# A change to a kernel

A Trainium2 kernel in raw Bass. Each change is traced through the code before it is run; then its result is given, and at the end why.

## The inputs

From the reference program:

~~~python
kernel_name = 'mk_seq_postln_d2_jaxref_r8_bf52e7'
~~~

The reference program's inputs, by name, type and shape:

~~~text
L0_attn_x: float32 [1, 2048, 128]
L0_attn_W_DKV: float32 [128, 32]
L0_attn_W_UK: float32 [32, 128]
L0_attn_W_UV: float32 [32, 128]
L0_attn_W_UQ: float32 [128, 128]
L0_attn_W_O: float32 [128, 128]
L0_ffn_weight_fp8: float32 [128, 128]
L0_ffn_bias: float32 [128]
L0_ffn_input_scale: float32 [1]
L0_ffn_weight_scale: float32 [1]
L1_attn_gamma: float32 [128]
L1_attn_beta: float32 [128]
L1_attn_W_proj: float32 [128, 128]
L1_attn_b_proj: float32 [128]
L1_attn_W_fc: float32 [128, 128]
L1_attn_b_fc: float32 [128]
L1_attn_W_bc: float32 [128, 128]
L1_attn_b_bc: float32 [128]
L1_attn_W_x1: float32 [128, 96]
L1_attn_b_x1: float32 [96]
L1_attn_W_dt1: float32 [64, 128]
L1_attn_b_dt1: float32 [128]
L1_attn_A_log1: float32 [128, 16]
L1_attn_D1: float32 [128]
L1_attn_W_x2: float32 [128, 96]
L1_attn_b_x2: float32 [96]
L1_attn_W_dt2: float32 [64, 128]
L1_attn_b_dt2: float32 [128]
L1_attn_A_log2: float32 [128, 16]
L1_attn_D2: float32 [128]
L1_ffn_Wqkv: float32 [6, 128, 3072]
L1_ffn_q_scale: float32 [6, 64]
L1_ffn_k_scale: float32 [6, 64]
L1_ffn_Wo: float32 [6, 1024, 128]
L1_ffn_ln_g: float32 [6, 128]
L1_ffn_ln_b: float32 [6, 128]
L1_ffn_W1: float32 [6, 128, 682]
L1_ffn_b1: float32 [6, 682]
L1_ffn_W2: float32 [6, 341, 128]
L1_ffn_b2: float32 [6, 128]
~~~

## The kernel

This version passes the check below. Parts that the changes do not touch are left out, as marked.

~~~python
from collections import namedtuple
from contextlib import ExitStack
import concourse.bass as bass
from concourse import mybir
ALU = mybir.AluOpType
ACT = mybir.ActivationFunctionType
AX = mybir.AxisListType
F32 = mybir.dt.float32
BF16 = mybir.dt.bfloat16
U32 = mybir.dt.uint32
P = 128
T = 2048
TILES = T // P
CH = 512
CHUNKS = T // CH
BASE = 8
def need(eng, counter, count):
    eng.wait_ge(counter, count + BASE)
# ... lines 19 to 66 left out
class Common:
    def __init__(self, nc, ctx):
        def sb(name, shape, dt=F32):
            return ctx.enter_context(nc.sbuf_tensor(name, shape, dt))
        self.xa = sb("xa", [P, T + 1])
        self.xb = sb("xb", [P, T + 1])
        self.ident = sb("ident", [P, P])
# ... lines 74 to 81 left out
        self.ps = ctx.enter_context(nc.psum_tensor("ps", [P, 8, CH], F32))
# ... lines 83 to 122 left out
A_SCALE = AD ** -0.5
# ... lines 124 to 130 left out
        def sb(name, shape, dt=F32):
            return ctx.enter_context(nc.sbuf_tensor("ap_" + name, shape, dt))
# ... lines 133 to 220 left out
CROWS = 32 + VW
CAUSAL_COUNTERS = ("vs_ready p1_scored p1_maxed m_neg m_a m_b m_c m_d m_turned m_kept s_done exped attended "
                   "ctx_left ctx_turned ctx_sum ctx_done")
def causal_phase(nc, c, m, q_stack, k_stack, mask_qk, mask_kq, ahead):
    with ExitStack() as ctx:
        def sb(name, shape, dt=F32):
            return ctx.enter_context(nc.sbuf_tensor("ac_" + name, shape, dt))
# ... lines 228 to 233 left out
        NM = sb("NM", [P, 4, 2])
# ... lines 235 to 246 left out
        o_bank = c.ps[:, 7, CH // 2:CH // 2 + 4 * CROWS]
# ... lines 248 to 274 left out
        def _(pe):
# ... lines 276 to 312 left out
            def attend(it, st, j):
                u, b = STEPS[st]
                n = units_before(st) + j
                need(pe, s.exped, it * STEP_UNITS + n + 2)
                if j == 0:
                    need(pe, s.ctx_left, it * len(STEPS) + st)
                    if st % CHUNKS == 0:
                        need(pe, s.vs_ready, it * 2 + u + 1)
                    if b == 0:
                        for h in range(2):
                            pe.matmul(c.ps[64 + 32 * h:64 + 32 * h + VW, 6, :], ZERO[:, 0:VW], ZERO[:, :],
                                      start=True, stop=False, skip_group_check=True)
                for e in range(2):
                    q0 = max(0, j + e - 4 * b) * P
                    for h in range(2):
                        row = 64 * e + 32 * h
                        mm = pe.matmul(c.ps[row:row + VW, 6, q0:CH], VS[:, u, j + e, h * VW:(h + 1) * VW],
                                       PT[:, (n + e) % 4, h, q0:CH], start=(j == 0 and q0 == 0),
                                       stop=j == UNITS[b] - 2, skip_group_check=True)
                mm.then_inc(s.attended, 1)
# ... lines 333 to 369 left out
        def _(act):
# ... lines 371 to 376 left out
            with act.Fori(0, PAIRS // 2) as it:
                for st, (u, b) in enumerate(STEPS):
                    for j in range(UNITS[b]):
# ... lines 380 to 383 left out
                        act.activation(PT[:, n % 4, :, q0:CH], c.ps[:, 2 * (n % 2):2 * (n % 2) + 2, q0:CH], ACT.Exp,
                                       scale=A_SCALE).then_inc(s.exped, 1)
# ... lines 386 to 449 left out
        def sb(name, shape, dt=F32):
            return ctx.enter_context(nc.sbuf_tensor("qz_" + name, shape, dt))
# ... lines 452 to 575 left out
def ssm_weights(nc, ctx, loaded, t):
    def sb(name, shape, dt=F32):
        return ctx.enter_context(nc.sbuf_tensor("sm_" + name, shape, dt))
# ... lines 579 to 583 left out
    VEC = sb("VEC", [P, 9])
# ... lines 585 to 602 left out
    before = ["mean1", "var1", "proj", "fc0", "fc1", "dt0", "dt1", "dl0", "dl1", "bc0", "bc1"]
# ... lines 604 to 609 left out
def ssm_phase(nc, c, x3, w):
    with ExitStack() as ctx:
        def sb(name, shape, dt=F32):
            return ctx.enter_context(nc.sbuf_tensor("sm_" + name, shape, dt))
        WP, WU, WX, WBC, WDT, VEC, BX, BBC, AL, SEL = w.tensors
# ... lines 615 to 622 left out
        VB = sb("VB", [P, 2, CH])
        VA = sb("VA", [P, 2, CH])
# ... lines 625 to 643 left out
        use = pre_uses()
        B_BANK, C_BANK, DA_BANK = (0, 1), (2, 3), (4, 5)
        y_bank, pre = c.ps[:, 6, :], c.ps[:, 7, :]
# ... lines 647 to 650 left out
        def _(pool):
# ... lines 652 to 663 left out
            def gate(b):
# ... lines 665 to 723 left out
        def _(pe):
# ... lines 725 to 773 left out
            def gather(g):
# ... lines 775 to 780 left out
                pe.matmul(y_bank, c.ident[:, :], HC[:, g % 4, :], start=False, stop=i == UNITS_SSM - 1,
                          skip_group_check=True).then_inc(s.y_acc, 1)
# ... lines 783 to 824 left out
        def _(act):
            act.wait_ge(w.loaded, 16 * len(w.loads))
            act.preload_act_table_set("natural_log_exp_and_others")
            act.activation(AL[:, :, :], AL[:, :, :], ACT.Exp).then_inc(s.alog, 1)
            act.wait_ge(s.alog, 1)
            act.activation(AL[:, :, :], AL[:, :, :], ACT.Copy, scale=-1.0).then_inc(s.alog, 1)
# ... lines 831 to 836 left out
            def root1(b):
                filled("var1", b)
                act.activation(RS1[:, :], pre, ACT.Ln, bias=c.eps6[:, 0:1]).then_inc(s.pre_left, 1)
                reach(act, s.pre_left, use["var1", b] + 1)
                act.activation(RS1[:, :], RS1[:, :], ACT.Exp, scale=-0.5).then_inc(s.rs1, 1)
            def affine(b):
                reach(act, s.scaled1, b + 1)
                act.activation(XN[:, :], CEN1[:, :], ACT.Identity, scale=VEC[:, 0:1], bias=VEC[:, 1:2]).then_inc(s.affined, 1)
            def keep_proj(b):
                filled("proj", b)
                act.activation(PJ[:, :], pre, ACT.Identity, bias=VEC[:, 2:3]).then_inc(s.pre_left, 1)
                reach(act, s.pre_left, use["proj", b] + 1)
                act.activation(SA[:, :], PJ[:, :], ACT.Abs).then_inc(s.pkept, 1)
            def sigmoid_exp(b):
                reach(act, s.pkept, b + 1)
                act.activation(SA[:, :], SA[:, :], ACT.Exp, scale=-1.0).then_inc(s.sig_e, 1)
            def sigmoid_log(b):
                reach(act, s.sig_e, b + 1)
                act.activation(SA[:, :], SA[:, :], ACT.Ln, bias=1.0).then_inc(s.sig_l, 1)
            def sigmoid(b):
                reach(act, s.sig_s, b + 1)
                act.activation(SG[:, :], SA[:, :], ACT.Exp).then_inc(s.sig_done, 1)
            def keep_v(b, part, k):
                filled(("fc%d", "dl%d")[part] % k, b)
                act.activation(VB[:, k, :], pre, ACT.Identity,
                               bias=VEC[:, 3 + part + 3 * k:4 + part + 3 * k]).then_inc(s.pre_left, 1)
            def soft_abs(b, part):
                reach(act, s.pre_left, use[("fc1", "dl1")[part], b] + 1)
                act.activation(VA[:, :, :], VB[:, :, :], ACT.Abs).then_inc(s.vabs, 1)
            def soft_exp(b, part):
                reach(act, s.vabs, 2 * b + part + 1)
                act.activation(VA[:, :, :], VA[:, :, :], ACT.Exp, scale=-1.0).then_inc(s.vexp, 1)
            def soft_log(b, part):
                reach(act, s.vexp, 2 * b + part + 1)
                act.activation(VA[:, :, :], VA[:, :, :], ACT.Ln, bias=1.0).then_inc(s.vlog, 1)
            def keep_rank(b, k):
                filled("dt%d" % k, b)
                act.activation(DT[:, k, :], pre[0:DT_RANK, :], ACT.Identity, bias=BX[:, k:k + 1]).then_inc(s.pre_left, 1)
                reach(act, s.pre_left, use["dt%d" % k, b] + 1)
                act.sem_inc(s.dtkept, 1)
            def keep_states(b, k):
                filled("bc%d" % k, b)
                act.activation(BCF[:, k, :], pre[0:3 * BC, :], ACT.Identity, bias=BBC[:, k:k + 1]).then_inc(s.pre_left, 1)
# ... lines 880 to 882 left out
            def root2(b):
                filled("var2", b)
                act.activation(RS2[:, :], pre, ACT.Ln, bias=c.eps5[:, 0:1]).then_inc(s.pre_left, 1)
                reach(act, s.pre_left, use["var2", b] + 1)
                act.activation(RS2[:, :], RS2[:, :], ACT.Exp, scale=-0.5).then_inc(s.rs2, 1)
            def keep_b(g):
                reach(act, s.b_done, g + 1)
                reach(act, s.dbu_done, g - 2)
                act.activation(BS[:, g % 3, :], c.ps[:, B_BANK[g % 2], :], ACT.Copy).then_inc(s.bs_done, 1)
            def decay(g):
# ... lines 893 to 897 left out
                act.activation(c.ps[:, DA_BANK[g % 2], :], DL[:, b % 2, k, :], ACT.Exp, scale=AL[:, k, n:n + 1]).then_inc(s.da_done, 1)
# ... lines 899 to 971 left out
        def _(dve):
# ... lines 973 to 981 left out
            def softplus_in(b):
                reach(dve, s.vlog, 2 * b + 1)
                dve.scalar_tensor_tensor(U[:, :, :], VB[:, :, :], 0.0, VA[:, :, :], ALU.max, ALU.add).then_inc(s.soft, 1)
            def softplus_step(b):
                reach(dve, s.vlog, 2 * b + 2)
                dve.scalar_tensor_tensor(DL[:, b % 2, :, :], VB[:, :, :], 0.0, VA[:, :, :], ALU.max, ALU.add).then_inc(s.soft, 1)
# ... lines 988 to 1000 left out
            def gated(b):
                reach(dve, s.y_acc, UNITS_SSM * (b + 1))
                reach(dve, s.gate, b + 1)
                dve.tensor_tensor(ACC[:, :], y_bank, Z[:, b % 2, :], ALU.mult).then_inc(s.gated, 1)
            def total(b):
                reach(dve, s.gated, b + 1)
                dve.scalar_tensor_tensor(ACC[:, :], xa(b), 2.0, ACC[:, :], ALU.mult, ALU.add).then_inc(s.total, 1)
# ... lines 1008 to 1012 left out
            def scan(g):
# ... lines 1014 to 1018 left out
                dve.tensor_tensor_scan(HS[:, g % 6, :], c.ps[:, DA_BANK[g % 2], :], DBU[:, g % 3, :], HL[:, i:i + 1],
                                       ALU.mult, ALU.add).then_inc(s.scanned, 1)
            def times_c(g):
# ... lines 1022 to 1025 left out
                dve.tensor_tensor(HC[:, g % 4, :], c.ps[:, C_BANK[g % 2], :], HS[:, g % 6, :], ALU.mult).then_inc(s.hc_done, 1)
# ... lines 1027 to 1064 left out
LAYERS = 6
HEADS = 16
DH = 64
INNER = HEADS * DH
WIN = 32
HALF = 64
SPAN = WIN + HALF
KEYS = P + WIN
# ... lines 1073 to 1090 stand in the diff
    def sb(name, shape, dt=F32):
        return ctx.enter_context(nc.sbuf_tensor("lo_" + name, shape, dt))
    ROPE = sb("ROPE", [P, TILES, 4 * DH])
    MASK = sb("MASK", [P, TILES + 1, 2 * SPAN], BF16)
    KFAC = sb("KFAC", [P, 1])
    return Early((ROPE, MASK, KFAC), [(ROPE[:, :, :], rope), (MASK[:, :, :], mask), (KFAC[:, :], kfac)], loaded)
def local_phase(nc, c, wqkv, q_scale, k_scale, wo, ln_g, ln_b, w1, b1, w2, b2, tables):
    with ExitStack() as ctx:
        def sb(name, shape, dt=F32):
            return ctx.enter_context(nc.sbuf_tensor("lo_" + name, shape, dt))
# ... lines 1101 to 1105 left out
        VEC = sb("VEC", [P, 3])
        QS = sb("QS", [P, 2, 4 * DH])
        TAB = sb("TAB", [P, 2, 4, GD])
        ROPE, MASK, KFAC = tables.tensors
        XS = sb("XS", [P, 2, P])
        SQ = sb("SQ", [P, 2, 2 * GD])
# ... lines 1112 to 1130 stand in the diff
        VE = sb("VE", [P, 4])
        RV = sb("RV", [P, 4])
        DIAG = sb("DIAG", [P, 4, P])
# ... lines 1134 to 1138 left out
        d = Counters(nc, ctx, "lod_", "wq0 wq1 wq2 wq3 wv0 wv1 wv2 wv3 wo ffn vec qs xs0 xs1 shifted win0 win1 win2 win3")
        qk_slices = (d.wq0, d.wq1, d.wq2, d.wq3)
        v_slices = (d.wv0, d.wv1, d.wv2, d.wv3)
# ... lines 1142 to 1155 stand in the diff
            for k in range(1, ALL_CHUNKS):
                chunk(k, (k - 1, (k - 1) % CHUNKS, ((k - 1) // CHUNKS + 1) * (16 * N_FFN)))
        LAST = (ALL_CHUNKS - 1, CHUNKS - 1, LAYERS * 16 * N_FFN)
        def within(G):
            return not isinstance(G, int) or 0 <= G < ALL_GROUPS
        block = ctx.enter_context(nc.Block())
        @block.sync
        def _(sp):
            def load_qs(l):
                if l > 0:
                    need(sp, s.tab_ready, TILES * (l - 1))
                for part, src in enumerate((q_scale, k_scale)):
                    row = QS[:, l % 2, :]
                    sp.dma_start(row[:, part * DH:(part + 1) * DH], src[bass.ds(l, 1), :].broadcast_to([P, DH])).then_inc(d.qs, 16)
                    for h in range(2):
                        o = (2 + part) * DH + h * (DH // 2)
                        sp.dma_start(row[:, o:o + DH // 2],
                                     src[bass.ds(l, 1), (1 - h) * (DH // 2):(2 - h) * (DH // 2)]
                                     .broadcast_to([P, DH // 2])).then_inc(d.qs, 16)
            def load_qk(l, g):
                need(sp, s.qk_done, 64 * l - 3 + g)
                src = wqkv[bass.ds(l, 1), :, 0:2 * INNER].rearrange("a p (b n) -> p (a b) n", b=2)
                sp.dma_start(W[:, g, 0:2 * GD].rearrange("p (b n) -> p b n", b=2),
                             src[:, :, GD * g:GD * (g + 1)]).then_inc(qk_slices[g], 16)
            def load_v(l, g):
                src = wqkv[bass.ds(l, 1), :, 2 * INNER + GD * g:2 * INNER + GD * (g + 1)].rearrange("a p n -> p (a n)")
                sp.dma_start(W[:, g, 2 * GD:3 * GD], src).then_inc(v_slices[g], 16)
            def load_wo(l):
                need(sp, s.projected, TILES * l)
                sp.dma_start(WO[:, :, :], wo[bass.ds(l, 1), :, :].rearrange("a (k p) n -> p (a k) n", p=P)).then_inc(d.wo, 16)
# ... lines 1186 to 1196 left out
            def stage(m, l, j):
                need(sp, s.ffn_done, l * CHUNKS + j // 4 - 3)
                for rows, first in ((slice(0, 64), 1), (slice(64, P), 0)):
                    sp.dma_start(XS[rows, j % 2, :], c.xa[rows, (j % TILES) * P + first:(j % TILES) * P + first + P]).then_inc(staged[j % 2], 16)
            def shift(k, ch):
                need(sp, s.resid, k * 4 + 4)
                need(sp, s.ln_centered, k)
                for rows, first in ((slice(0, 64), 1), (slice(64, P), 0)):
                    sp.dma_start(XS2[rows, :], c.xb[rows, ch * CH + first:ch * CH + first + CH]).then_inc(d.shifted, 16)
            def window(n, j, g):
# ... lines 1207 to 1209 left out
                sp.dma_start(VA[WIN:SPAN, par, g, :, :], VT[0:HALF, g, :, :]).then_inc(windows[g], 16)
                sp.dma_start(VB[0:SPAN, par, g, :, :], VT[WIN:P, g, :, :]).then_inc(windows[g], 16)
                need(sp, s.attended, G - 3)
                sp.dma_start(VA[0:WIN, 1 - par, g, :, :], VT[P - WIN:P, g, :, :]).then_inc(windows[g], 16)
            def layer(l, first=False, last=False):
                for j in range(TILES):
                    n = l * TILES + j
                    for g in range(GROUPS):
                        window(n, j, g)
                        if not last and j * 4 + g >= 58 and j * 4 + g < 62:
# ... lines 1220 to 1230 stand in the diff
                        if g == 3 and not (last and j >= TILES - 2):
                            stage(n + 2, l, j + 2)
            for m in range(2):
# ... lines 1234 to 1242 left out
            for l in range(LAYERS):
                layer(l, first=l == 0, last=l == LAYERS - 1)
            shift(ALL_CHUNKS - 1, CHUNKS - 1)
        @block.gpsimd
        def _(pool):
# ... lines 1248 to 1254 stand in the diff
            def keep_prev(G, g):
                need(pool, s.scored, G - 3)
                pool.tensor_tensor(QKB[:, g, 2:4, 0:WIN], QKB[:, g, 2:4, P:KEYS],
                                   KFAC[:, :].unsqueeze(2).to_broadcast([P, 2, WIN]), ALU.mult).then_inc(s.kprev, 1)
# ... lines 1259 to 1269 stand in the diff
                    need(pool, s.roped, m * 4 - 4)
                t = (k % CHUNKS) * 4 + j
                row = ROPE[:, bass.ds(t, 1), part * DH:(part + 1) * DH].to_broadcast([P, GH, DH])
                qs = QS[:, bass.ds((k // CHUNKS) % 2, 1), part * DH:(part + 1) * DH].to_broadcast([P, GH, DH])
# ... lines 1274 to 1276 left out
            def piece(p, ffn):
                k, fch, load = ffn
                if p == VAR:
                    need(pool, s.ln_eps, k + 1)
                    pool.tensor_tensor(RV[:, :], VE[:, :], MHALF[:, 0:1].to_broadcast([P, 4]), ALU.pow).then_inc(s.ln_rstd, 1)
                    need(pool, s.ln_rstd, k + 1)
                    need(pool, s.ln_spread, k)
                    pool.tensor_tensor(DIAG[:, :, :], c.ident[:, :].unsqueeze(1).to_broadcast([P, 4, P]),
                                       RV[:, :].unsqueeze(2).to_broadcast([P, 4, P]), ALU.mult).then_inc(s.ln_diag, 1)
                if p == SPREAD:
                    pool.wait_ge(d.ffn, load)
                    need(pool, s.normed, k + 1)
                    pool.tensor_tensor(XN[:, :], XN[:, :], VEC[:, 0:1].to_broadcast([P, CH]), ALU.mult).then_inc(s.graded, 1)
                    need(pool, s.graded, k + 1)
                    pool.tensor_tensor(XN[:, :], XN[:, :], VEC[:, 1:2].to_broadcast([P, CH]), ALU.add).then_inc(s.affined, 1)
# ... lines 1292 to 1301 stand in the diff
                if within(4 * (n + ahead)):
                    table(n + ahead, k + (j + ahead) // 4, (j + ahead) % 4, (g + 2) % 4)
                if ffn is not None and p < PIECES:
                    piece(p, ffn)
# ... lines 1306 to 1309 left out
            def first():
                for at in range(-12, 0):
                    step(-1, at // 4 + 4, at % 4)
            chunks(pool, chunk, first)
            for p in range(PIECES):
                piece(p, LAST)
        @block.tensor
# ... lines 1317 to 1342 stand in the diff
                pe.wait_ge(staged[j % 2], (2 * k + j // 2) * 32 + 32)
                need(pe, s.roped, G - 1)
                pe.matmul(c.ps[:, QK_B[par], :], XS[:, j % 2, :], W[:, g, 0:2 * GD], start=True, stop=True).then_inc(s.qk_done, 1)
            def turn(G, par):
                need(pe, s.scaled, G + 1)
                need(pe, s.qk_kept, G)
                for b in range(4):
# ... lines 1350 to 1363 stand in the diff
            def score(G, g, t):
                need(pe, s.qk_kept, G + 1)
                need(pe, s.exped, G)
# ... lines 1367 to 1369 left out
                for i in range(2):
                    for b in range(2):
                        for h in range(2):
                            m = pe.matmul(s_bank[HALF * b:HALF * (b + 1), h, i * SPAN:(i + 1) * SPAN],
                                          QKB[64 * h:64 * h + 64, g, i, WIN + HALF * b:WIN + HALF * (b + 1)],
                                          QKB[64 * h:64 * h + 64, g, 2 + i, HALF * b:HALF * b + SPAN],
                                          start=False, stop=True, skip_group_check=True)
                m.then_inc(s.scored, 1)
# ... lines 1378 to 1408 stand in the diff
                    need(pe, s.ln_squared, k + 1)
                    for i in range(4):
                        m = pe.matmul(f_bank[:, i:i + 1], c.ln_sq[:, i * P:(i + 1) * P], c.avg[:, 0:1],
                                      start=i == 0, stop=True, skip_group_check=True)
                    m.then_inc(s.ln_var, 1)
                if p == SPREAD:
                    need(pe, s.ln_diag, k + 1)
                    pe.matmul(f_bank, ONES[:, :], DIAG[:, :, :].rearrange("p a b -> p (a b)"),
# ... lines 1417 to 1430 stand in the diff
            def step(k, j, g, p=None, ffn=None):
                n = k * 4 + j
                G = n * 4 + g
                if within(G + 4):
                    proj_v(G + 4, n + 1, g, (j + 1) % 2, (k + (j + 1) // 4) // CHUNKS if j == 3 else None)
                if within(G + 7):
# ... lines 1437 to 1456 stand in the diff
                        step(k, j, g, 4 * j + g, ffn)
            def first():
# ... lines 1459 to 1481 stand in the diff
                act.activation(SQ[:, par, :], c.ps[:, QK_B[par], :], ACT.Square).then_inc(s.squared, 1)
            def pt_keep(G, par):
# ... lines 1484 to 1495 stand in the diff
                act.activation(QKB[:, g, :, WIN:KEYS], c.ps[:, T_B, :].rearrange("p (b t) -> p b t", b=4), ACT.Copy).then_inc(s.qk_kept, 1)
            def piece(p, ffn):
                k, fch, load = ffn
                if p == MEAN:
# ... lines 1500 to 1502 left out
                if p in GATE:
# ... lines 1504 to 1509 left out
                    act.activation(GT[0:w, j, :], f_bank[0:w, :], ACT.Identity, bias=B1[0:w, 1, j:j + 1]).then_inc(s.gate_kept, 1)
                if p == GATE[-1]:
                    need(act, s.gate_kept, k * 3 + 3)
                    act.activation(GT[:, 0:2, :], GT[:, 0:2, :], ACT.Gelu)
                    act.activation(GT[0:w, 2, :], GT[0:w, 2, :], ACT.Gelu).then_inc(s.gelud, 1)
                    act.preload_act_table_set("natural_log_exp_and_others")
# ... lines 1516 to 1533 stand in the diff
                for j in range(4):
                    for g in range(GROUPS):
                        step(k, j, g, 4 * j + g, ffn)
            def first():
                act.preload_act_table_set("natural_log_exp_and_others")
# ... lines 1539 to 1556 stand in the diff
                dve.tensor_scalar(SSM[:, par, :], SS[:, par, :], 1e-24, None, ALU.max).then_inc(s.clamped, 1)
            def v_keep(G, n, g):
                need(dve, s.v_done, G + 1)
                if not isinstance(n, int) or n > 0:
                    dve.wait_ge(windows[g], n * 48)
                dve.tensor_copy(VT[:, g, :, 0:DH], v_bank.rearrange("p (h e) -> p h e", h=GH)).then_inc(s.v_kept, 1)
# ... lines 1563 to 1570 left out
            def rope_cos(G, par, slot):
                need(dve, s.turned, G - 1)
                dve.tensor_tensor(TB[:, par, :], c.ps[:, QK_B[par], :], TAB[:, slot, 0:2, :].rearrange("p q d -> p (q d)"),
                                  ALU.mult).then_inc(s.roped, 1)
            def sums(G, par):
                need(dve, s.squared, G + 1)
                dve.tensor_reduce(SS[:, par, :], SQ[:, par, :].rearrange("p (h e) -> p h e", e=DH), AX.X,
# ... lines 1578 to 1584 stand in the diff
            def residual(n, t):
                need(dve, s.projected, n + 1)
                dve.tensor_tensor(c.xb[:, bass.ds(t * P + 1, P)], y_bank, c.xa[:, bass.ds(t * P + 1, P)],
                                  ALU.add).then_inc(s.resid, 1)
            def piece(p, ffn):
                k, fch, load = ffn
                if p == MEAN:
                    need(dve, s.ln_mean, k + 1)
                    need(dve, s.ln_squared, k)
                    dve.tensor_tensor(c.ln_cen[:, :], XS2[:, :], f_bank, ALU.subtract).then_inc(s.ln_centered, 1)
                if p == VAR:
                    need(dve, s.ln_var, k + 1)
                    need(dve, s.ln_rstd, k)
                    dve.tensor_scalar(VE[:, :], f_bank[:, 0:4], 1e-5, None, ALU.add).then_inc(s.ln_eps, 1)
                if p == SPREAD:
                    need(dve, s.ln_spread, k + 1)
                    need(dve, s.val, k * 3)
                    dve.tensor_tensor(XN[:, :], c.ln_cen[:, :], f_bank, ALU.mult).then_inc(s.normed, 1)
                if p in VAL:
# ... lines 1604 to 1610 left out
                    dve.scalar_tensor_tensor(H[0:w, j, :], f_bank[0:w, :], B1[0:w, 0, j:j + 1], GT[0:w, j, :],
                                             ALU.add, ALU.mult).then_inc(s.gated, 1)
                if p == DOWN:
# ... lines 1614 to 1616 left out
                    dve.scalar_tensor_tensor(c.xa[:, bass.ds(fch * CH + 1, CH)], f_bank, VEC[:, 2:3],
                                             c.xb[:, bass.ds(fch * CH + 1, CH)], ALU.add, ALU.add).then_inc(s.ffn_done, 1)
            def step(k, j, g, p=None, ffn=None):
                n = k * 4 + j
                G = n * 4 + g
                if within(G + 5):
                    clamp(G + 5, (g + 1) % 2)
                if within(G + 6):
# ... lines 1625 to 1639 stand in the diff
                    m = j + (g + 7) // 4
                    rope_sin(G + 7, n + (g + 7) // 4, (g + 1) % 2, m % 2)
            def chunk(k, ffn):
                for j in range(4):
                    for g in range(GROUPS):
                        step(k, j, g, 4 * j + g, ffn)
            def first():
# ... lines 1647 to 1652 stand in the diff
    with ExitStack() as ctx:
        s = Counters(nc, ctx, "st_", LN_NAMES + " summed turned kept stored")
        y_tok = ctx.enter_context(nc.sbuf_tensor("y_tok", [P, TILES, P], F32))
        start_counters(nc, [s.ln_mean, s.ln_centered, s.ln_squared, s.ln_var, s.ln_sd, s.ln_rstd, s.ln_done])
# ... lines 1657 to 1682 left out
        def _(dve):
            for b in range(CHUNKS):
                dve.tensor_tensor(x(b), x3[:, CH * b:CH * (b + 1)], y(b), ALU.add).then_inc(s.summed, 1)
# ... lines 1686 to 1715 left out
def constants():
# ... lines 1717 to 1725 left out
    scale = base[None, :] ** power[:, None]
    both = lambda a: np.concatenate([a, a], -1)
# ... lines 1728 to 1760 left out
~~~

## The check

Each version is built for the chip and then run in the instruction-level simulator with its race detector on. The run must end, and the outputs must be finite and agree with the reference within bounds. A version can fail by a data race, a semaphore race, a deadlock, NaN or inf, wrong values, a read of memory that it has not written, or a refusal by the build. The simulator fills memory that was never written with NaN and refuses most reads of bytes that still belong to an earlier tile.

## Change 1, to the kernel above

~~~diff
--- before.py
+++ after.py
@@ -1073,18 +1073,17 @@
 GROUPS = 4
 GH = HEADS // GROUPS
 GD = GH * DH
-VCOLS = DH + 1
 HID = 341
 HPART = [(0, 128), (128, 128), (256, HID - 256)]
 ALL_TILES = LAYERS * TILES
 ALL_GROUPS = ALL_TILES * GROUPS
 ALL_CHUNKS = LAYERS * CHUNKS
 LN_SCALE = 2.0 ** 16
-SHIFT, MEAN, VAR, SPREAD, GATE, VAL, DOWN = 0, 2, 3, 4, (5, 6, 7), (9, 10, 11), 12
-PIECES = 13
+MEAN, VAR, SPREAD, GATE, VAL, DOWN = 3, 4, 5, (6, 7, 8), (10, 11, 12), 13
+PIECES = 14
 LOCAL_COUNTERS = ("tab_ready qk_done v_done squared v_kept summed roped clamped norm_log norm_a "
                   "scaled rotated kprev turned qk_kept scored maxed exped p_turned pt_kept "
-                  "attended recipd o_kept o_turned ot_kept projected resid graded affined gelud gate "
+                  "biased totaled recipd p_scaled attended ot_kept projected resid graded affined gelud gate "
                   "val gated down ffn_done gate_kept ln_mean ln_centered ln_squared ln_var "
                   "ln_eps ln_rstd normed ln_diag ln_spread")
 def local_tables(nc, ctx, loaded, rope, mask, kfac):
@@ -1112,19 +1111,20 @@
         SS = sb("SS", [P, 2, 2 * GH])
         SSM = sb("SSM", [P, 2, 2 * GH])
         LG = sb("LG", [P, 2, 2 * GH])
-        A = sb("A", [P, 2, 2 * GH])
+        A = sb("A", [P, 4, 2 * GH])
         MHALF = sb("MHALF", [P, 1])
         TB = sb("TB", [P, 2, 2 * GD])
         RB = sb("RB", [P, 2, 2 * GD])
         QKB = sb("QKB", [P, GROUPS, 4, KEYS])
-        VT = sb("VT", [P, GROUPS, GH, VCOLS])
-        VA = sb("VA", [P, 2, GROUPS, GH, VCOLS])
-        VB = sb("VB", [P, 2, GROUPS, GH, VCOLS])
+        VT = sb("VT", [P, GROUPS, GH, DH])
+        VA = sb("VA", [P, 2, GROUPS, GH, DH])
+        VB = sb("VB", [P, 2, GROUPS, GH, DH])
         NM = sb("NM", [P, 2, GH])
         PR = sb("PR", [P, 2, GH, SPAN])
-        RI = sb("RI", [P, GH])
+        NB = sb("NB", [P, 2, GH])
+        TOTAL = sb("TOTAL", [P, GH])
+        RI = sb("RI", [P, 2, GH])
         PTS = sb("PTS", [P, 2, GH * P])
-        ON = sb("ON", [P, 2, GD])
         OTS = sb("OTS", [P, INNER // P, P])
         XS2 = sb("XS2", [P, CH])
         XN = sb("XN", [P, CH])
@@ -1142,14 +1142,13 @@
         staged = (d.xs0, d.xs1)
         windows = (d.win0, d.win1, d.win2, d.win3)
         N_FFN = 6 + 6
-        QK_B, T_B, S_B, V_B, PT_B, O_B = (0, 1), 2, 3, 5, 6, 7
+        QK_B, T_B, S_B, V_B, PT_B, F_B = (0, 1), 2, 3, 5, 6, 7
         s_bank = c.ps[:, S_B:S_B + 2, 0:2 * SPAN]
         v_bank = c.ps[:, V_B, 0:GD]
-        y_bank = c.ps[:, V_B, 0:P]
+        y_bank = c.ps[:, S_B, CH - P:CH]
         pt_bank = c.ps[0:SPAN, PT_B, :]
-        f_bank = c.ps[:, O_B, :]
-        o_bank = c.ps[:, O_B, 0:GH * VCOLS].rearrange("p (h e) -> p h e", h=GH)
-        ot_bank = c.ps[:, V_B, 0:GD]
+        f_bank = c.ps[:, F_B, :]
+        ot_bank = c.ps[:, V_B, GD:2 * GD].rearrange("p (i t) -> p i t", i=2)
         def chunks(eng, chunk, first):
             first()
             chunk(0, None)
@@ -1220,11 +1219,11 @@
                             load_qk(l + 1, j * 4 + g - 58)
                         if not last and j == TILES - 1:
                             load_v(l + 1, g)
-                        if j % 4 == 1 and g == 0 and not (first and j == 1):
+                        if j % 4 == 1 and g == 1 and not (first and j == 1):
                             shift(l * CHUNKS + j // 4 - 1, (j // 4 - 1) % CHUNKS)
-                        if not first and j == 1 and g == 1:
+                        if not first and j == 1 and g == 2:
                             load_wo(l)
-                        if not first and j == 4 and g == 3:
+                        if not first and j == 5 and g == 0:
                             load_ffn(l)
                         if not last and j == 8 and g == 1:
                             load_qs(l + 1)
@@ -1248,7 +1247,6 @@
             pool.memset(MHALF[:, :], -0.5)
             pool.memset(ONES[:, :], 1.0)
             pool.memset(VA[:, :, :, :, :], 0.0)
-            pool.memset(VT[:, :, :, DH:VCOLS], 1.0)
             pool.memset(QKB[:, :, :, :], 0.0).then_inc(d.vec, 1)
             pool.wait_ge(tables.loaded, 48)
             pool.wait_ge(d.vec, 1)
@@ -1259,11 +1257,19 @@
             def rotate(G, par):
                 need(pool, s.roped, G + 1)
                 pool.tensor_tensor(TB[:, par, :], TB[:, par, :], RB[:, par, :], ALU.add).then_inc(s.rotated, 1)
-            def scale(G, par):
+            def scale(G, par, g):
                 need(pool, s.rotated, G + 1)
                 need(pool, s.norm_a, G + 1)
-                tb = TB[:, par, :].rearrange("p (h e) -> p h e", e=DH)
-                pool.tensor_tensor(tb, tb, A[:, par, :].unsqueeze(2).to_broadcast([P, 2 * GH, DH]), ALU.mult).then_inc(s.scaled, 1)
+                tb = TB[:, par, GD:2 * GD].rearrange("p (h e) -> p h e", e=DH)
+                pool.tensor_tensor(tb, tb, A[:, g, GH:2 * GH].unsqueeze(2).to_broadcast([P, GH, DH]), ALU.mult).then_inc(s.scaled, 1)
+            def bias(G, par, g):
+                need(pool, s.maxed, G + 1)
+                need(pool, s.exped, G - 1)
+                pool.tensor_tensor(NB[:, par, :], NM[:, par, :], A[:, g, 0:GH], ALU.mult).then_inc(s.biased, 1)
+            def weight(G, par):
+                need(pool, s.recipd, G + 1)
+                pool.tensor_tensor(PR[:, par, :, :], PR[:, par, :, :], RI[:, par, :].unsqueeze(2).to_broadcast([P, GH, SPAN]),
+                                   ALU.mult).then_inc(s.p_scaled, 1)
             def table(m, k, j, part):
                 if part == 0:
                     pool.wait_ge(d.qs, (k // CHUNKS) * 96 + 96)
@@ -1292,10 +1298,14 @@
             def step(k, j, g, p=None, ffn=None):
                 n = k * 4 + j
                 G = n * 4 + g
+                if within(G + 2):
+                    bias(G + 2, g % 2, (g + 2) % 4)
+                if within(G + 1):
+                    weight(G + 1, (g + 1) % 2)
                 if within(G + 5):
                     keep_prev(G + 5, (g + 1) % 4)
                 if within(G + 4):
-                    scale(G + 4, g % 2)
+                    scale(G + 4, g % 2, g)
                 if within(G + 5):
                     rotate(G + 5, (g + 1) % 2)
                 ahead = 3 if g >= 2 else 2
@@ -1317,26 +1327,18 @@
         def _(pe):
             pe.wait_ge(tables.loaded, 48)
             pe.wait_ge(d.vec, 1)
-            def attend(G, n, par, g, slot, p, ffn):
+            def attend(G, n, par, g, slot):
                 need(pe, s.pt_kept, G + 1)
+                need(pe, s.ot_kept, G)
                 pe.wait_ge(windows[g], n * 48 + 48)
-                if ffn is not None:
-                    piece_left(p, ffn)
-                for h in range(GH):
+                for i in range(2):
                     for b, v in enumerate((VA, VB)):
-                        m = pe.matmul(c.ps[HALF * b:HALF * (b + 1), O_B, h * VCOLS:(h + 1) * VCOLS],
-                                      PTS[0:SPAN, par, h * P + HALF * b:h * P + HALF * (b + 1)],
-                                      v[0:SPAN, slot, g, h, :], start=True, stop=True, skip_group_check=True)
+                        for a in range(2):
+                            h = 2 * i + a
+                            m = pe.matmul(ot_bank[DH * a:DH * (a + 1), i, HALF * b:HALF * (b + 1)], v[0:SPAN, slot, g, h, :],
+                                          PTS[0:SPAN, par, h * P + HALF * b:h * P + HALF * (b + 1)],
+                                          start=True, stop=True, skip_group_check=True)
                 m.then_inc(s.attended, 1)
-            def turn_out(G, par):
-                if isinstance(G, int) and G >= ALL_GROUPS - 4:
-                    need(pe, s.ot_kept, G)
-                    need(pe, s.resid, G // 4)
-                need(pe, s.o_kept, G + 1)
-                need(pe, s.v_kept, min(G + 5, ALL_GROUPS) if isinstance(G, int) else G + 5)
-                for b in range(2):
-                    m = pe.transpose(ot_bank[:, b * P:(b + 1) * P], ON[:, par, b * P:(b + 1) * P], c.ident[:, :])
-                m.then_inc(s.o_turned, 1)
             def proj_qk(G, k, j, par, g, layer):
                 if layer is not None:
                     pe.wait_ge(qk_slices[g], layer * 16 + 16)
@@ -1350,14 +1352,15 @@
                     m = pe.transpose(c.ps[:, T_B, b * P:(b + 1) * P], TB[:, par, b * P:(b + 1) * P], c.ident[:, :])
                 m.then_inc(s.turned, 1)
             def pturn(G, par):
-                need(pe, s.exped, G + 1)
+                need(pe, s.p_scaled, G + 1)
                 need(pe, s.pt_kept, G)
                 for h in range(GH):
                     m = pe.transpose(pt_bank[:, h * P:(h + 1) * P], PR[:, par, h, :], c.ident[:, :])
                 m.then_inc(s.p_turned, 1)
-            def project(n, k):
+            def project(n):
                 need(pe, s.ot_kept, 4 * n + 4)
-                pe.wait_ge(d.wo, 16 * (k // CHUNKS) + 16)
+                need(pe, s.resid, n)
+                pe.wait_ge(d.wo, 16 * (n // TILES) + 16)
                 for i in range(INNER // P):
                     m = pe.matmul(y_bank, WO[:, i, :], OTS[:, i, :], start=(i == 0), stop=(i == INNER // P - 1))
                 m.then_inc(s.projected, 1)
@@ -1378,31 +1381,12 @@
             def proj_v(G, n, g, slot, layer):
                 if layer is not None:
                     pe.wait_ge(v_slices[g], layer * 16 + 16)
-                if not isinstance(G, int) or G >= 4:
-                    if g == 0:
-                        need(pe, s.resid, n - 1)
-                    else:
-                        need(pe, s.ot_kept, G - 4)
-                if isinstance(G, int) and G < 5:
-                    need(pe, s.v_kept, G)
+                need(pe, s.v_kept, G)
                 pe.matmul(v_bank, XS[:, slot, :], W[:, g, 2 * GD:3 * GD], start=True, stop=True).then_inc(s.v_done, 1)
-            def piece_left(p, ffn):
-                k = ffn[0]
-                if p == MEAN:
-                    need(pe, s.ln_centered, k + 1)
-                if p == VAR:
-                    need(pe, s.ln_eps, k + 1)
-                if p == SPREAD:
-                    need(pe, s.normed, k + 1)
-                if p in GATE:
-                    need(pe, s.gate_kept, k * 3 + (GATE.index(p) + 1))
-                if p in VAL:
-                    need(pe, s.gated, k * 3 + (VAL.index(p) + 1))
-                if p == DOWN:
-                    need(pe, s.ffn_done, k + 1)
             def piece(p, ffn):
                 k, fch, load = ffn
                 if p == MEAN:
+                    need(pe, s.ffn_done, k)
                     pe.wait_ge(d.shifted, k * 32 + 32)
                     pe.matmul(f_bank, c.avg[:, :], XS2[:, :], start=True, stop=True).then_inc(s.ln_mean, 1)
                 if p == VAR:
@@ -1417,14 +1401,21 @@
                               start=True, stop=True).then_inc(s.ln_spread, 1)
                 if p in GATE:
                     h0, w = HPART[GATE.index(p)]
+                    if p > GATE[0]:
+                        need(pe, s.gate_kept, k * 3 + GATE.index(p))
                     if p == GATE[0]:
                         pe.wait_ge(d.ffn, load)
                         need(pe, s.affined, k + 1)
                     pe.matmul(f_bank[0:w, :], W1[:, HID + h0:HID + h0 + w], XN[:, :], start=True, stop=True).then_inc(s.gate, 1)
                 if p in VAL:
                     h0, w = HPART[VAL.index(p)]
+                    if p == VAL[0]:
+                        need(pe, s.gate_kept, k * 3 + 3)
+                    else:
+                        need(pe, s.gated, k * 3 + VAL.index(p))
                     pe.matmul(f_bank[0:w, :], W1[:, h0:h0 + w], XN[:, :], start=True, stop=True).then_inc(s.val, 1)
                 if p == DOWN:
+                    need(pe, s.gated, k * 3 + 3)
                     for j, (h0, w) in enumerate(HPART):
                         m = pe.matmul(f_bank, W2[0:w, j, :], H[0:w, j, :], start=(j == 0), stop=(j == 2))
                     m.then_inc(s.down, 1)
@@ -1437,20 +1428,18 @@
                     m = j + (g + 7) // 4
                     proj_qk(G + 7, k, m, (g + 1) % 2, (g + 3) % 4,
                             (k + m // 4) // CHUNKS if m % 4 == 0 else None)
-                if within(G):
-                    turn_out(G, g % 2)
                 if ffn is not None and p < PIECES:
                     piece(p, ffn)
                 if within(G + 4):
                     turn(G + 4, g % 2)
-                if within(G + 2):
-                    pturn(G + 2, g % 2)
-                if within(G) and g == GROUPS - 1:
-                    project(n, k)
+                if within(G + 1):
+                    pturn(G + 1, (g + 1) % 2)
+                if within(G - 1) and g == 0:
+                    project(n - 1)
                 if within(G + 3):
                     score(G + 3, (g + 3) % 4, (k % CHUNKS) * 4 + j + (g + 3) // 4)
-                if within(G + 1):
-                    attend(G + 1, n + (g + 1) // 4, (g + 1) % 2, (g + 1) % 4, (j + (g + 1) // 4) % 2, p, ffn)
+                if within(G):
+                    attend(G, n, g % 2, g, j % 2)
             def chunk(k, ffn):
                 for j in range(4):
                     for g in range(GROUPS):
@@ -1459,23 +1448,23 @@
                 for at in range(-8, 0):
                     step(-1, at // 4 + 4, at % 4)
             chunks(pe, chunk, first)
+            step(ALL_CHUNKS, 0, 0)
             for p in range(PIECES):
                 piece(p, LAST)
-                piece_left(p, LAST)
         @block.scalar
         def _(act):
-            def exps(G, par):
-                need(act, s.maxed, G + 1)
+            def exps(G, par, g):
+                need(act, s.biased, G + 1)
                 need(act, s.p_turned, G - 1)
                 for h in range(GH):
                     m = act.activation(PR[:, par, h, :], s_bank[:, h % 2, (h // 2) * SPAN:(h // 2 + 1) * SPAN], ACT.Exp,
-                                       bias=NM[:, par, h:h + 1])
+                                       scale=A[:, g, h:h + 1], bias=NB[:, par, h:h + 1])
                 m.then_inc(s.exped, 1)
             def ot_keep(G, n, g):
-                need(act, s.o_turned, G + 1)
+                need(act, s.attended, G + 1)
                 if g == 0:
                     need(act, s.projected, n)
-                act.activation(OTS[:, 2 * g:2 * g + 2, :], ot_bank.rearrange("p (b t) -> p b t", b=2), ACT.Copy).then_inc(s.ot_kept, 1)
+                act.activation(OTS[:, 2 * g:2 * g + 2, :], ot_bank, ACT.Copy).then_inc(s.ot_kept, 1)
             def square(G, par):
                 need(act, s.qk_done, G + 1)
                 need(act, s.summed, G - 1)
@@ -1484,12 +1473,13 @@
                 need(act, s.p_turned, G + 1)
                 need(act, s.attended, G - 1)
                 act.activation(PTS[0:SPAN, par, :], pt_bank, ACT.Copy).then_inc(s.pt_kept, 1)
-            def norm(G, par):
+            def norm(G, par, g):
                 need(act, s.clamped, G + 1)
                 act.activation(LG[:, par, :], SSM[:, par, :], ACT.Ln, scale=LN_SCALE).then_inc(s.norm_log, 1)
                 need(act, s.norm_log, G + 1)
-                need(act, s.scaled, G - 1)
-                act.activation(A[:, par, :], LG[:, par, :], ACT.Exp, scale=-0.5).then_inc(s.norm_a, 1)
+                need(act, s.scaled, G - 3)
+                need(act, s.biased, G - 3)
+                act.activation(A[:, g, :], LG[:, par, :], ACT.Exp, scale=-0.5).then_inc(s.norm_a, 1)
             def keep(G, g):
                 need(act, s.turned, G + 1)
                 need(act, s.kprev, G + 1)
@@ -1516,18 +1506,18 @@
             def step(k, j, g, p=None, ffn=None):
                 n = k * 4 + j
                 G = n * 4 + g
+                if within(G - 1):
+                    ot_keep(G - 1, n if g else n - 1, (g - 1) % 4)
                 if within(G + 6):
                     square(G + 6, g % 2)
-                if within(G + 1):
-                    pt_keep(G + 1, (g + 1) % 2)
+                if within(G):
+                    pt_keep(G, g % 2)
                 if within(G + 3):
                     keep(G + 3, (g + 3) % 4)
                 if within(G + 2):
-                    exps(G + 2, g % 2)
-                if within(G):
-                    ot_keep(G, n, g)
+                    exps(G + 2, g % 2, (g + 2) % 4)
                 if within(G + 5):
-                    norm(G + 5, (g + 1) % 2)
+                    norm(G + 5, (g + 1) % 2, (g + 1) % 4)
                 if ffn is not None and p < PIECES:
                     piece(p, ffn)
             def chunk(k, ffn):
@@ -1539,18 +1529,18 @@
                 for at in range(-8, 0):
                     step(-1, at // 4 + 4, at % 4)
             chunks(act, chunk, first)
+            step(ALL_CHUNKS, 0, 0)
             for p in range(PIECES):
                 piece(p, LAST)
         @block.vector
         def _(dve):
-            def recip(G):
-                need(dve, s.attended, G + 1)
-                dve.reciprocal(RI[:, :], o_bank[:, :, DH]).then_inc(s.recipd, 1)
-            def weight(G, par):
-                need(dve, s.recipd, G + 1)
-                need(dve, s.o_turned, G - 1)
-                dve.tensor_tensor(ON[:, par, :].rearrange("p (h e) -> p h e", h=GH), o_bank[:, :, 0:DH],
-                                  RI[:, :].unsqueeze(2).to_broadcast([P, GH, DH]), ALU.mult).then_inc(s.o_kept, 1)
+            def total(G, par):
+                need(dve, s.exped, G + 1)
+                dve.tensor_reduce(TOTAL[:, :], PR[:, par, :, :], AX.X, ALU.add).then_inc(s.totaled, 1)
+            def recip(G, par):
+                need(dve, s.totaled, G + 1)
+                need(dve, s.p_scaled, G - 1)
+                dve.reciprocal(RI[:, par, :], TOTAL[:, :]).then_inc(s.recipd, 1)
             def clamp(G, par):
                 need(dve, s.summed, G + 1)
                 need(dve, s.norm_log, G - 1)
@@ -1578,7 +1568,7 @@
                                   ALU.add).then_inc(s.summed, 1)
             def maxes(G, par):
                 need(dve, s.scored, G + 1)
-                need(dve, s.exped, G - 1)
+                need(dve, s.biased, G - 1)
                 dve.tensor_reduce(NM[:, par, :].rearrange("p (i h) -> p h i", h=2),
                                   s_bank.rearrange("p h (i e) -> p h i e", i=2), AX.X, ALU.max,
                                   negate=True).then_inc(s.maxed, 1)
@@ -1625,15 +1615,15 @@
                     sums(G + 6, g % 2)
                 if ffn is not None and p < PIECES:
                     piece(p, ffn)
-                if within(G) and g == GROUPS - 1:
-                    residual(n, (k % CHUNKS) * 4 + j)
+                if within(G - 2) and g == 1:
+                    residual(n - 1, (n - 1) % TILES)
                 if within(G + 6):
                     rope_cos(G + 6, g % 2, (j + (g + 6) // 4) % 2)
                 if within(G + 3):
                     maxes(G + 3, (g + 1) % 2)
-                if within(G + 1):
-                    recip(G + 1)
-                    weight(G + 1, (g + 1) % 2)
+                if within(G + 2):
+                    total(G + 2, g % 2)
+                    recip(G + 2, g % 2)
                 if within(G + 5):
                     v_keep(G + 5, n + (g + 5) // 4, (g + 1) % 4)
                 if within(G + 7):
@@ -1647,6 +1637,7 @@
                 for at in range(-8, 0):
                     step(-1, at // 4 + 4, at % 4)
             chunks(dve, chunk, first)
+            step(ALL_CHUNKS, 0, 1)
             for p in range(PIECES):
                 piece(p, LAST)
 def store_phase(nc, c, x3, out):
~~~

### Trace

1. Hunks in order.
 - Constants: `VCOLS` gone, piece slots renumbered to 3..13, `PIECES = 14`. Counters lose `o_kept o_turned`, gain `biased totaled p_scaled`.
 - Buffers: `A` has 4 slots; `VT`, `VA`, `VB` lose the ones column; `NB`, `TOTAL`, `RI[P,2,GH]` are new; `ON` is gone.
 - PSUM: `y_bank` moves to bank 3 columns 384..511; `ot_bank` to bank 5 columns 256..511; `f_bank` is alone in bank 7.
 - SP: `shift`, `load_wo`, `load_ffn` one slot later.
 - Pool: the ones memset goes; k-only `scale`, new `bias` and `weight`.
 - PE: `attend` writes the transposed output; `turn_out` and `piece_left` go; `project` runs one group late; waits move into `piece`.
 - ACT: `exps` takes scale and `NB`; `ot_keep`, `pt_keep`, `norm` shift.
 - DVE: `total`/`recip` replace the old pair; `residual` is late; extra tail steps appear.

2. Does each tail step reach its last item? ALL_GROUPS is 384. PE `step(ALL_CHUNKS, 0, 0)` has G=384, so `within(G - 1)` gives 383 and `project(95)`. ACT gives `ot_keep(383, 95, 3)`. DVE has G=385, so `within(G - 2)` gives 383 and `residual(95)`. At G=1, G-2 is -1 and residual(-1) is skipped; at G=5 residual(0) runs. Closed.

3. `A` slots: `norm(G)` overwrites group G-4. It waits `scaled, G - 3` and `biased, G - 3`, exactly the readers of G-4 on Pool. `exps(G-4)` is earlier on ACT, and its completion is implied by the later score, max and bias chain that ACT awaited. `bias(G)` reads A two steps after `scale(G)` waited `norm_a, G + 1`. Closed.

4. `NM`, `NB`, `PR`, `RI`: `maxes` waits `biased, G - 1`; `bias` waits `exped, G - 1`; `exps` waits `p_turned, G - 1`; `recip` waits `p_scaled, G - 1`. `weight` follows `recipd`, hence `total`'s read. `pturn` waits `p_scaled, G + 1`. TOTAL is written and read on DVE with the `totaled` wait between. Closed.

5. Values of `attend`: stationary V is [96,64], moving P is [96,64], output [64,64] at partitions 0 or 64. Head h=2i+a lands at partitions 64a, block i, matching the former transposed ON and `WO[:, i, :]`. `A[:, g, h]` is per query token on the same partition as the score row. NM's order `(i h)` gives h=2i+h', matching `s_bank[:, h % 2, h // 2]`. The mask is now multiplied by A as well. Its value is in left-out lines, so nothing rests on it.

6. Deadlock, middle trip G. PE `pturn(G+1)` needs Pool weight(G+1), which needs DVE recip(G+1) at step G-1. PE `score(G+3)` needs ACT exps(G+2), from Pool bias(G+2), from DVE maxes(G+2) at step G-1. DVE v_keep(G+5) at step G waits for proj_v(G+5), first in PE step G+1; apart from SP's DMAs, PE step G needs only ACT and Pool step G and earlier DVE work, with its own piece needing DVE pieces of previous steps. No cycle.

7. SP: chunk k MEAN is PE step 16k+3. SP issues its shift at 16k+5 after a window that needs attended 16k+2 (attend(16k+1), step 16k+1) and v_kept 16k+6 (DVE step 16k). `resid` 4k comes from DVE step 16k+1. Both precede MEAN. `load_wo` at relative group 6 needs attended up to relative group 2, before project at relative step 4. `load_ffn` at relative 20 precedes SPREAD at 21. Closed.

8. `f_bank` without `piece_left`: MEAN waits `ffn_done, k`; VAR waits `ln_squared`, after `ln_centered`; SPREAD waits `ln_diag`, after `ln_eps`; GATE[0] waits `affined`, after `normed`; later pieces wait `gate_kept` or `gated`. Each reader is covered. Closed.

9. Bank 5: what separates `ot_keep(G-1)` from `proj_v(G+4)`? PE step G-1 ends with `attend(G-1)`. Its increment releases ACT's `need(act, s.attended, G + 1)` and the copy of columns 256..511. PE's next instruction is `proj_v(G+4)` into columns 0..255, all 128 partitions. Its waits are `need(pe, s.v_kept, G)` (v_keep(G+3), DVE step G-2) and at times a weight slice. Neither concerns `ot_kept`; the deleted branch held `need(pe, s.ot_kept, G - 4)`. Bytes are disjoint, but bank and quadrants are the same. The Trainium skill's PSUM page says two engines on one bank × quadrant at once raise a collision even at disjoint columns, and that ordering must be by bank.

10. The opposite pair: `attend(G)` writes bank 5 while DVE `v_keep(G+4)` may read it. attend waits `pt_kept`, `ot_kept, G` and the window of group G, none implying v_kept G+5. The deleted `turn_out` had `need(pe, s.v_kept, min(G + 5, ...))`. The second pair is open too.

11. Bank 3: `project(n-1)` at step G waits `ot_kept, 4n`, `resid` and `wo`. ACT signals ot_keep(G-1) first and then proceeds to `exps(G+2)`, reading bank 3 columns 0..191. PE's wait for that exp is in `score(G+3)`, after project. So project's write and exps are unordered. `residual(n-1)` can likewise meet `score(G+4)`, whose waits are on qk_kept and exped, not resid. The bytes are disjoint, as columns 384..511 are clear of scores.

12. Could the written bits damage values? Scores, V and output are each completed in PE program order before another group opens in that bank, and `first_mm` clears bits, not data. No wrong sum follows.

13. Weighing: slots, counts, layout and progress close. What remains is unordered sharing of banks 5 and 3 between PE and ACT or DVE. The bank 5 pair in step 9 is met first, since one increment releases the reader while PE goes straight to the writer. The check counts a PSUM bank conflict as a data race, so that failure is forecast, with doubt over whether disjoint columns are reported.

Verdict before the run: it fails with a data race (chance of passing: 45 in 100).

### Result

The version failed with a data race.

~~~text
PsumBankConflict: PSUM bank conflict (core 0): PE WRITE(ps) and the earlier DVE READ(ps) both use PSUM bank 5, partitions 0-31, and nothing orders them: the earlier instruction is DVE instruction #1388 and engine PE is only synchronized with DVE instructions through #1387.
Prior Instruction I-42956 : DVE TensorCopy wait:S[lod_win0]>=48 out=[dt.float32@lo_VT_set:[[1024, 128], [1, 256]]] in=[dt.float32@ps_set+2560:[[4096, 128], [1, 256]]]  update:S[lo_v_kept]++1
Current Instruction I-16450 :  PE Matmult wait:S[lod_win0]>=48 out=[dt.float32@ps_set+2816:[[4096, 64], [1, 64]]] in=[dt.float32@lo_PTS_set:[[1024, 96], [1, 64]], dt.float32@lo_VA_set:[[2048, 96], [1, 64]]] start_tensor_calc=True stop_tensor_calc=True tile_size=(128, 64) tile_position=(0, 0) 
~~~

## Trying a fix

Step 10 found it: `lod_win0` at 48 identifies `attend(0)` (PE) against `v_keep(4)` (DVE), sharing bank 5 unordered. `attend` must wait for `v_kept`. Steps 9 and 11 name sibling gaps: `proj_v` lacks `ot_kept`, `project` lacks `exped`, `score` lacks `resid`; the last requires `residual` before `maxes(G + 3)`.

~~~diff
--- before.py
+++ after.py
@@ -1331,4 +1331,5 @@
                 need(pe, s.pt_kept, G + 1)
                 need(pe, s.ot_kept, G)
+                need(pe, s.v_kept, min(G + 5, ALL_GROUPS))
                 pe.wait_ge(windows[g], n * 48 + 48)
                 for i in range(2):
@@ -1361,4 +1362,5 @@
                 need(pe, s.ot_kept, 4 * n + 4)
                 need(pe, s.resid, n)
+                need(pe, s.exped, min(4 * n + 7, ALL_GROUPS))
                 pe.wait_ge(d.wo, 16 * (n // TILES) + 16)
                 for i in range(INNER // P):
@@ -1366,4 +1368,5 @@
                 m.then_inc(s.projected, 1)
             def score(G, g, t):
+                need(pe, s.resid, (G - 3) // 4)
                 need(pe, s.qk_kept, G + 1)
                 need(pe, s.exped, G)
@@ -1383,4 +1386,5 @@
                     pe.wait_ge(v_slices[g], layer * 16 + 16)
                 need(pe, s.v_kept, G)
+                need(pe, s.ot_kept, G - 4)
                 pe.matmul(v_bank, XS[:, slot, :], W[:, g, 2 * GD:3 * GD], start=True, stop=True).then_inc(s.v_done, 1)
             def piece(p, ffn):
@@ -1616,5 +1620,5 @@
                 if ffn is not None and p < PIECES:
                     piece(p, ffn)
-                if within(G - 2) and g == 1:
+                if within(G - 1) and g == 0:
                     residual(n - 1, (n - 1) % TILES)
                 if within(G + 6):
@@ -1638,5 +1642,5 @@
                     step(-1, at // 4 + 4, at % 4)
             chunks(dve, chunk, first)
-            step(ALL_CHUNKS, 0, 1)
+            step(ALL_CHUNKS, 0, 0)
             for p in range(PIECES):
                 piece(p, LAST)
~~~

Bank 5 now alternates: `proj_v(G + 4)` follows `ot_keep(G - 1)`, and `attend(G)` follows `v_keep(G + 4)`. In bank 3, `project` follows `exps(G + 2)`, and `score(G + 3)` follows `residual`, now in the same DVE step before `maxes(G + 3)`. The tail step still reaches `residual(95)`. The added waits look free of a cycle, since each awaited item needs only earlier PE work. The remaining risk is the left-out mask value, now multiplied by `A`, or another hidden order. Chance of passing: 77 in 100.

The patched version failed with a data race.

~~~text
RaceCondition: Single-core race (core 0)
WRITE(lo_TOTAL) without proper synchronization with prior op READ(lo_TOTAL) which is DVE instruction #4678, but this WRITE is only synchronized with DVE instructions through #4677.
Prior Instruction I-53220 : DVE Reciprocal wait:S[lo_p_scaled]>=389 out=[dt.float32@lo_RI_set:[[8, 128], [1, 4]]] in=[dt.float32@lo_TOTAL_set:[[4, 128], [1, 4]]]  update:S[lo_recipd]++1
Current Instruction I-53225 : DVE TensorReduce wait:S[lo_exped]>=392 out=[dt.float32@lo_TOTAL_set:[[4, 128], [1, 4]]] in=[dt.float32@lo_PR_set+384:[[768, 128], [96, 4], [1, 96]]] op=AluOpType.add axis=AxisListType.X  update:S[lo_totaled]++1
~~~

### A second try, on top of the first

The bank conflict is gone; another fault of change 1, which it hid, now shows. The prior read waits `p_scaled` at 389, so with `BASE` 8 it is `recip(382)`; the write waits `exped` at 392, so it is `total(383)`. `TOTAL` has one slot, and `total` waits only for `exped`. In every earlier step `maxes(G + 3)` stands before `total(G + 2)` and waits for `score(G + 3)`, which PE issues after `pturn(G + 1)`; that one waits for `weight(G + 1)` and so for `recip(G + 1)`. At step 381 `maxes(384)` is skipped, and the borrowed order with it. `total` must itself wait until the previous `recip` has finished, a count of G in `recipd`. The other new buffers, `RI` and `NB`, carry waits of their own.

~~~diff
--- before.py
+++ after.py
@@ -1541,4 +1541,5 @@
             def total(G, par):
                 need(dve, s.exped, G + 1)
+                need(dve, s.recipd, G)
                 dve.tensor_reduce(TOTAL[:, :], PR[:, par, :, :], AX.X, ALU.add).then_inc(s.totaled, 1)
             def recip(G, par):
~~~

`recip(G - 1)` brings `recipd` to G, so `total(G)` now follows its read of `TOTAL` in every step, the last included; for group 0 the count is the base. The awaited instruction precedes `total(G)` on DVE and needs nothing later, so no cycle arises. The run had already reached group 383. What remains is the tail, with `project(95)`, `residual(95)` and the `LAST` pieces, and then the values, where the scaled mask is the main doubt. Chance of passing: 84 in 100.

The patched version passed the check.

The run confirms both orders: the two banks and, in the last group, `TOTAL`. Nothing was run on a chip. The patch cures the faults and keeps the change's layout. The waits on `ot_kept`, `exped` and `resid`, with the moved `residual`, were never tested alone. It gives up part of the change: `residual` is no longer one slot after `project`. The first try's "the last requires `residual` before `maxes(G + 3)`" holds only because its wait is on `score(4n + 3)`, for which `maxes(4n + 3)` waits. A wait on `score(4n + 4)`, the pair of step 11, would not have needed the move, but it would have left `residual(n - 1)` unordered with the read of bank 3 by `exps(4n + 3)`.

## Why change 1 failed

The deciding rule is in the first message and on the Trainium skill's PSUM page: two engines are kept apart by bank and quadrant, even for disjoint columns. Before the change, `turn_out` and the old branch of `proj_v` held the bank 5 waits, and `y_bank` was not in bank 3.

The second fault has its own rule, from the second message: a compute instruction that rewrites a one-slot buffer needs a wait that covers the previous reader, or an explicit drain between them where both are on one engine; the same engine's order alone is not enough.

A chip can be harmed by the first: the PSUM page measured TensorE writes against VectorE reads, and ScalarE reads against VectorE reads, raising `PSUM_COLLISION` and spoiling the reads.

The trace in hindsight. The forecast was right, and step 10 found the reported pair.

Step 13 is false in "The bank 5 pair in step 9 is met first". That pair's earliest case is `ot_keep(0)` against `proj_v(5)`, and `proj_v(5)` is issued after `attend(0)`. The result settles the doubt over whether disjoint columns are reported. The pairs of steps 9 and 11 were never reported by a run; the patched version orders them.

Step 13 is also false in "between PE and ACT or DVE", and step 11 misses the same pair: change 1 leaves an ACT read and a DVE read of bank 3 unordered as well, `exps(4n + 3)` and `residual(n - 1)`. No run reported it, and the patched version orders it, because `residual` now precedes `maxes(4n + 3)`.

Step 1 says that `norm` shifts, but it still runs for group G + 5; only its slot of `A` and its waits change.

Step 4 is false in its "Closed" for `TOTAL`, and step 13 repeats it with "slots, counts, layout and progress close". The write-then-read wait alone does not keep `total(G + 1)` from overwriting what `recip(G)` reads. The second run showed this only in the last group, where the order lent by `maxes` ends.

Step 12 leans on left-out lines of `score`.

To carry over. When an output is moved into free columns of a PSUM bank that another engine still reads, check that any two accesses to that bank and quadrant by different engines are ordered, reads against reads included, and look for deleted waits that used to order them. For a buffer whose slot is written again, check also that a wait, direct or through other engines, or an explicit drain where both are on one engine, orders the next write after the last read, in the final items of the pipeline too.
